# A change to a kernel

A Trainium2 kernel in raw Bass. Each change is traced through the code before it is run; then its result is given, and at the end why.

## The inputs

From the reference program:

~~~python
kernel_name = 'mk_lm_tower_d2_tok_ids1024_r4_1094bd'
~~~

The reference program's inputs, by name, type and shape:

~~~text
x: int32 [8, 256]
mask_BS_i1_0: int32 [8, 256]
L0_tok_emb: float32 [28, 256]
L0_tok_pca_lookup: float32 [28, 20]
L0_tok_proj_w: float32 [20, 256]
L0_tok_proj_b: float32 [256]
L0_tok_fus_w: float32 [512, 256]
L0_tok_fus_b: float32 [256]
L0_tok_ln_g: float32 [256]
L0_tok_ln_b: float32 [256]
L0_attn_wq: float32 [256, 256]
L0_attn_aq: float32 [16, 256]
L0_attn_bq: float32 [256, 16]
L0_attn_wk: float32 [256, 256]
L0_attn_ak: float32 [16, 256]
L0_attn_bk: float32 [256, 16]
L0_attn_wv: float32 [256, 256]
L0_attn_av: float32 [16, 256]
L0_attn_bv: float32 [256, 16]
L0_attn_wo: float32 [256, 256]
L0_attn_ao: float32 [16, 256]
L0_attn_bo: float32 [256, 16]
L0_ffn_w_gate: float32 [704, 256]
L0_ffn_w_up: float32 [704, 256]
L0_ffn_w_down: float32 [256, 704]
L1_attn_w_qkv: float32 [256, 3072]
L1_attn_b_qkv: float32 [3072]
L1_attn_w_out: float32 [1024, 256]
L1_attn_b_out: float32 [256]
L1_attn_ln_gamma: float32 [256]
L1_attn_ln_beta: float32 [256]
L1_ffn_Wqkv: float32 [6, 256, 3072]
L1_ffn_q_scale: float32 [6, 64]
L1_ffn_k_scale: float32 [6, 64]
L1_ffn_Wo: float32 [6, 1024, 256]
L1_ffn_ln_g: float32 [6, 256]
L1_ffn_ln_b: float32 [6, 256]
L1_ffn_W1: float32 [6, 256, 1364]
L1_ffn_b1: float32 [6, 1364]
L1_ffn_W2: float32 [6, 682, 256]
L1_ffn_b2: float32 [6, 256]
~~~

## The kernel

This version passes the check below. Parts that the changes do not touch are left out, as marked.

~~~python
from contextlib import ExitStack
import numpy as np
import concourse.bass as bass
from concourse import mybir
F32 = mybir.dt.float32
I32 = mybir.dt.int32
ALU = mybir.AluOpType
ACT = mybir.ActivationFunctionType
AX = mybir.AxisListType
P = 128
B, S, D = 8, 256, 256
KD = D // P
PAD = S + 1
SLOTS = B + 1
H, HD = 16, 64
INNER = H * HD
HG = 4
NG = H // HG
GW = HG * HD
QT = S // P
# ... lines 21 to 27 left out
BLK = 16
# ... lines 29 to 31 left out
def wait(eng, sem, value):
    if isinstance(value, int) and value <= 0:
        return
    eng.wait_ge(sem, value)
class Phase:
    def __init__(self, nc, name):
        self.nc, self.name, self.stack, self.sems = nc, name, ExitStack(), []
    def sb(self, name, shape, dt=F32):
        return self.stack.enter_context(self.nc.sbuf_tensor(f"{self.name}_{name}", shape, dt))
    def psum(self, name, shape, dt=F32):
        return self.stack.enter_context(self.nc.psum_tensor(f"{self.name}_{name}", shape, dt))
    def sem(self, name):
        s = self.stack.enter_context(self.nc.semaphore(f"{self.name}_{name}"))
        self.sems.append(s)
        return s
# ... lines 47 to 51 left out
def tokens(x, k, b, n=1, shift=False):
    v = x[:, k, :].rearrange("p (b t) -> p b t", t=PAD)
    at = 0 if shift and k == 1 else 1
    return v[:, bass.ds(b, n), at:at + S]
def layer_norm(nc, name, src, dst, ones, eps, shift=False, gamma=None, beta=None):
    ph = Phase(nc, name)
    sq = ph.sb("sq", [P, KD, B * S])
    std = ph.sb("std", [P, B * S])
    stats = ph.psum("stats", [P, B, 2, S])
    mean_ready, centred, squared = ph.sem("mean_ready"), ph.sem("centred"), ph.sem("squared")
    var_ready, std_ready, rstd_ready = ph.sem("var_ready"), ph.sem("std_ready"), ph.sem("rstd_ready")
    scaled = ph.sem("scaled")
    def psum_at(b, which):
        return stats[:, bass.ds(b, 1), which, :].rearrange("p a t -> p (a t)")
    with nc.Block() as block:
        @block.tensor
        def _(pe):
            with pe.Fori(0, B) as b:
                for k in range(KD):
                    mm = pe.matmul(psum_at(b, 0), ones[:, :], tokens(src, k, b, 1, shift).rearrange("p a t -> p (a t)"),
                                   start=(k == 0), stop=(k == KD - 1))
                mm.then_inc(mean_ready, 1)
            with pe.Fori(0, B) as b:
                pe.wait_ge(squared, b + 1)
                for k in range(KD):
                    mm = pe.matmul(psum_at(b, 1), ones[:, :], sq[:, k, bass.ds(b * S, S)],
                                   start=(k == 0), stop=(k == KD - 1))
                mm.then_inc(var_ready, 1)
        @block.scalar
        def _(act):
            with act.Fori(0, B) as b:
                act.wait_ge(centred, b + 1)
                for k in range(KD):
                    op = act.activation(sq[:, k, bass.ds(b * S, S)], tokens(dst, k, b).rearrange("p a t -> p (a t)"),
                                        ACT.Square)
                op.then_inc(squared, 1)
            with act.Fori(0, B) as b:
                act.wait_ge(var_ready, b + 1)
                act.activation(std[:, bass.ds(b * S, S)], psum_at(b, 1), ACT.Sqrt, bias=eps[:, :]).then_inc(std_ready, 1)
            if gamma is not None:
                with act.Fori(0, B) as b:
                    act.wait_ge(scaled, b + 1)
                    for k in range(KD):
                        view = tokens(dst, k, b).rearrange("p a t -> p (a t)")
                        act.activation(view, view, ACT.Identity, bias=beta[:, k:k + 1], scale=gamma[:, k:k + 1])
        @block.vector
        def _(dve):
            with dve.Fori(0, B) as b:
                dve.wait_ge(mean_ready, b + 1)
                for k in range(KD):
                    op = dve.tensor_tensor(tokens(dst, k, b).rearrange("p a t -> p (a t)"),
                                           tokens(src, k, b, 1, shift).rearrange("p a t -> p (a t)"),
                                           psum_at(b, 0), ALU.subtract)
                op.then_inc(centred, 1)
            with dve.Fori(0, B) as b:
                dve.wait_ge(std_ready, b + 1)
                s = std[:, bass.ds(b * S, S)]
                dve.reciprocal(s, s).then_inc(rstd_ready, 1)
                dve.wait_ge(rstd_ready, b + 1)
                for k in range(KD):
                    view = tokens(dst, k, b).rearrange("p a t -> p (a t)")
                    op = dve.tensor_tensor(view, view, s, ALU.mult)
                op.then_inc(scaled, 1)
    ph.close()
def attention(nc, name, kind, src, res, w_in, w_out, ident, mask, scale, keys, bias_in, bias_out,
              cos, sin, expo, loads):
# ... lines 118 to 124 stand in the diff
    q_t = ph.sb("q_t", [P, 2, 2, S])
    k_t = ph.sb("k_t", [P, 2, 2, S])
    v_sb = ph.sb("v_sb", [P, 2, QT, GW])
    probs = ph.sb("probs", [P, 4, QT, S])
# ... lines 129 to 144 stand in the diff
    score_full, score_free, max_ready = ph.sem("score_full"), ph.sem("score_free"), ph.sem("max_ready")
# ... lines 146 to 158 stand in the diff
        return [(kt, qt) for qt in range(QT) for kt in range(QT)
                if keys[qt][0] < (kt + 1) * P and keys[qt][1] > kt * P]
    with nc.Block() as block:
# ... lines 162 to 169 stand in the diff
                if part < 2:
                    for k in range(KD):
                        w = w_in[:, k, 0:2 * INNER].rearrange("p (s n) -> p s n", s=2)[:, :, g * GW:(g + 1) * GW]
                        mm = pe.matmul(bank, xs[:, k, part * P:(part + 1) * P], w, start=(k == 0), stop=(k == KD - 1))
                else:
                    for t in range(QT):
                        for k in range(KD):
                            mm = pe.matmul(bank[:, t * GW:(t + 1) * GW], xs[:, k, t * P:(t + 1) * P],
                                           w_in[:, k, 2 * INNER + g * GW:2 * INNER + (g + 1) * GW],
                                           start=(k == 0), stop=(k == KD - 1))
                mm.then_inc(proj_full, 1)
            def turn(src_tiles, fill):
                wait(pe, turn_free, fill)
# ... lines 183 to 194 stand in the diff
                    wait(pe, turn_free, k_fill(G) + 1)
                wait(pe, score_free, N - 1)
                r = slice((j % 2) * HD, (j % 2 + 1) * HD)
                for qt in range(QT):
                    a, z = keys[qt]
                    mm = pe.matmul(score_ps[:, j % 2, qt, a:z], q_t[r, g % 2, j // 2, qt * P:(qt + 1) * P],
                                   k_t[r, g % 2, j // 2, a:z], start=True, stop=True)
                mm.then_inc(score_full, 1)
            def turn_probs(N, j):
                wait(pe, exp_done, N + 1)
                wait(pe, pt_ready, N)
                for kt, qt in blocks():
                    mm = pe.transpose(probs_t_ps[:, kt, qt * P:(qt + 1) * P], probs[:, j, qt, kt * P:(kt + 1) * P], ident[:, :])
                mm.then_inc(pt_full, 1)
# ... lines 209 to 271 stand in the diff
            body(B, forward=False)
# ... lines 273 to 286 stand in the diff
                dst = (q_t, k_t)[which][:, g % 2, :, :]
                act.activation(dst, turn_ps[:, :, :], ACT.Copy).then_inc(turn_free, 1)
# ... lines 289 to 299 stand in the diff
                wait(act, val_done, N - 1)
                if len(blocks()) == QT * QT:
                    op = act.activation(probs_t[:, j % 2, :, :], probs_t_ps[:, :, :], ACT.Copy)
                else:
                    act.activation(probs_t[:, j % 2, 0, :], probs_t_ps[:, 0, :], ACT.Copy)
                    op = act.activation(probs_t[:, j % 2, 1, P:S], probs_t_ps[:, 1, P:S], ACT.Copy)
# ... lines 306 to 348 stand in the diff
            body(B, forward=False)
        @block.vector
        def _(dve):
            def maxima(N, j):
                wait(dve, score_full, N + 1)
                wait(dve, pt_full, N - 3)
                dve.sem_inc(dve_hold, 1)
                for qt in range(QT):
                    a, z = keys[qt]
                    op = dve.tensor_tensor_reduce(probs[:, j, qt, a:z], score_ps[:, j % 2, qt, a:z], mask[:, qt, a:z],
                                                  1.0, -3e38, ALU.add, ALU.max, row_max[:, j, qt:qt + 1])
                op.then_inc(score_free, 1)
# ... lines 361 to 382 stand in the diff
                    op = dve.tensor_tensor(view(qk_rot[:, t, :])[:, :, :, lo:lo + half], view(bank)[:, :, :, other:other + half],
# ... lines 384 to 467 stand in the diff
        @block.sync
        def _(sp):
            for n, (dst, source) in enumerate(loads):
                sp.dma_start(dst, source).then_inc(loaded, 16)
            wait(sp, loaded, 16 * len(loads))
    ph.close()
def feed_forward(nc, name, src, res, w1, b1, w2, b2, loads):
    ph = Phase(nc, name)
    CH = 2 * S
    gate = ph.sb("gate", [P, 2, CH])
    hid = ph.sb("hid", [P, FT, CH])
    up_ps = ph.psum("up_ps", [P, 2, 2, CH])
    down_ps = ph.psum("down_ps", [P, 2, KD, CH])
    up_full, gate_ready, hid_ready = ph.sem("up_full"), ph.sem("gate_ready"), ph.sem("hid_ready")
    down_full, res_done, loaded = ph.sem("down_full"), ph.sem("res_done"), ph.sem("loaded")
    width = [min(P, FF - m * P) for m in range(FT)]
    with nc.Block() as block:
        @block.tensor
        def _(pe):
            def up(c, m):
                wait(pe, hid_ready, FT * c + m - 1)
                for part in (0, 1):
                    for k in range(KD):
                        mm = pe.matmul(up_ps[0:width[m], m % 2, part, :].rearrange("p (b t) -> p b t", t=S),
                                       w1[:, k, part * FF + m * P:part * FF + m * P + width[m]],
                                       tokens(src, k, 2 * c, 2), start=(k == 0), stop=(k == KD - 1))
                mm.then_inc(up_full, 1)
            def down(c, parity, m):
                wait(pe, hid_ready, FT * c + m + 1)
                if m == 0:
                    wait(pe, res_done, c - 1)
                for n in range(KD):
                    mm = pe.matmul(down_ps[:, parity, n, :], w2[0:width[m], m, n * P:(n + 1) * P], hid[0:width[m], m, :],
                                   start=(m == 0), stop=(m == FT - 1))
                if m == FT - 1:
                    mm.then_inc(down_full, 1)
            def body(c, parity):
                for m in range(FT + 2):
                    if m < FT:
                        up(c, m)
                    if m >= 2:
                        down(c, parity, m - 2)
            body(0, 0)
            body(1, 1)
            with pe.Fori(1, B // 4) as c:
# ... lines 513 to 526 left out
        def _(dve):
            def add(c, parity):
                wait(dve, down_full, c + 1)
                for n in range(KD):
                    r = tokens(res, n, 2 * c, 2)
                    op = dve.scalar_tensor_tensor(r, down_ps[:, parity, n, :].rearrange("p (b t) -> p b t", t=S),
                                                  b2[:, n:n + 1], r, ALU.add, ALU.add)
                op.then_inc(res_done, 1)
            def body(c, parity):
                for m in range(FT):
# ... lines 537 to 540 left out
                    dve.scalar_tensor_tensor(hid[0:w, m, :], up_ps[0:w, m % 2, 0, :], b1[0:w, m:m + 1],
                                             gate[0:w, m % 2, :], ALU.add, ALU.mult).then_inc(hid_ready, 1)
                add(c, parity)
# ... lines 544 to 549 left out
        def _(sp):
            for dst, source in loads:
                sp.dma_start(dst, source).then_inc(loaded, 16)
            wait(sp, loaded, 16 * len(loads))
    ph.close()
def token_features(nc, consts, dram, emb, pca, proj, proj_b, fus, fus_b, dst, loads):
    ph = Phase(nc, "tok")
    CH = 2 * S
# ... lines 558 to 565 left out
    look_ps = ph.psum("look_ps", [P, KD + 1, CH])
    proj_ps = ph.psum("proj_ps", [P, KD, CH])
    fus_ps = ph.psum("fus_ps", [P, KD, CH])
    got_ids, loaded, zeroed, step = ph.sem("got_ids"), ph.sem("loaded"), ph.sem("zeroed"), ph.sem("step")
    looked, kept, windowed, projected = ph.sem("looked"), ph.sem("kept"), ph.sem("windowed"), ph.sem("projected")
    biased, fused, stored, added = ph.sem("biased"), ph.sem("fused"), ph.sem("stored"), ph.sem("added")
    chunk = lambda x, c: x[:, bass.ds(c * CH, CH)]
    with nc.Block() as block:
        @block.sync
        def _(sp):
            sp.dma_start(ids[:, :], dram["x"].unsqueeze(0).broadcast_to([V, B * S])).then_inc(got_ids, 16)
            sp.dma_start(mask_i[:, :], dram["mask"].unsqueeze(0).broadcast_to([PCA, B * S])).then_inc(got_ids, 16)
            for d, source in loads:
                sp.dma_start(d, source).then_inc(loaded, 16)
            wait(sp, loaded, 16 * len(loads))
        @block.vector
        def _(dve):
# ... lines 583 to 589 left out
            dve.tensor_tensor(length[:, :, :], mask[:, :, 0:S], mask[:, :, 1:S + 1], ALU.add).then_inc(step, 1)
            dve.wait_ge(step, 3)
            dve.tensor_tensor(length[:, :, :], length[:, :, :], mask[:, :, 2:S + 2], ALU.add).then_inc(step, 1)
# ... lines 593 to 595 left out
            dve.reciprocal(length[:, :, :], length[:, :, :]).then_inc(step, 1)
            dve.wait_ge(step, 6)
            with dve.Fori(0, B // 2) as c:
                two = lambda x, lo=0: x[:, bass.ds(c * 2, 2), lo:lo + S]
                dve.wait_ge(looked, c + 1)
                dve.tensor_tensor(two(masked, 1), look_ps[0:PCA, KD, :].rearrange("p (b t) -> p b t", t=S), two(mask, 1),
                                  ALU.mult).then_inc(added, 1)
                dve.wait_ge(added, 4 * c + 1)
                dve.tensor_tensor(two(window), two(masked, 0), two(masked, 1), ALU.add).then_inc(added, 1)
                dve.wait_ge(added, 4 * c + 2)
                dve.tensor_tensor(two(window), two(window), two(masked, 2), ALU.add).then_inc(added, 1)
                dve.wait_ge(added, 4 * c + 3)
                dve.tensor_tensor(two(window), two(window), two(length), ALU.mult).then_inc(added, 1)
# ... lines 609 to 611 left out
                for m in range(KD):
                    op = dve.tensor_scalar(tokens(dst, m, c * 2, 2), fus_ps[:, m, :].rearrange("p (b t) -> p b t", t=S),
# ... lines 614 to 625 left out
        def _(pe):
            def chunk_of(c):
# ... lines 628 to 632 left out
                for m in range(KD):
                    mm = pe.matmul(proj_ps[:, m, :], proj[:, m * P:(m + 1) * P],
                                   window[:, bass.ds(c * 2, 2), :].rearrange("p b t -> p (b t)"), start=True, stop=True)
                mm.then_inc(projected, 1)
                pe.wait_ge(biased, c + 1)
                wait(pe, stored, c)
                for m in range(KD):
                    for k in range(2 * KD):
                        mm = pe.matmul(fus_ps[:, m, :], fus[:, k, m * P:(m + 1) * P], comb[:, k, :],
                                       start=(k == 0), stop=(k == 2 * KD - 1))
                mm.then_inc(fused, 1)
# ... lines 644 to 648 left out
def merge_lora(nc, w_in, w_out, a_in, b_in, a_out, b_out):
    ph = Phase(nc, "lora")
    RANK = 16
    ps = ph.psum("ps", [P, 8, 512])
    full, done = ph.sem("full"), ph.sem("done")
# ... lines 654 to 657 left out
    with nc.Block() as block:
        @block.tensor
        def _(pe):
            for n, (w, a, b) in enumerate(pieces):
                wait(pe, done, n - 7)
                pe.matmul(ps[:, n % 8, 0:w.shape[1]], a, b, start=True, stop=True).then_inc(full, 1)
        @block.vector
        def _(dve):
            for n, (w, a, b) in enumerate(pieces):
                dve.wait_ge(full, n + 1)
                dve.scalar_tensor_tensor(w, ps[:, n % 8, 0:w.shape[1]], 1.0 / RANK, w, ALU.mult, ALU.add).then_inc(done, 1)
    ph.close()
class Quantiser:
    STEPS = 14
    def __init__(self, ph, rows, n):
        self.step = ph.sem("quant_step")
# ... lines 674 to 676 left out
        self.scale = ph.sb("scale", [P, rows * n // BLK])
        self.inverse = ph.sb("inverse", [P, rows * n // BLK])
    def __call__(self, dve, out, mag, sign, level, before):
        n = mag.shape[1]
        sc, inv = self.scale[:, 0:n // BLK], self.inverse[:, 0:n // BLK]
# ... lines 682 to 702 left out
def quantise_weights(nc, gate_t, up_t, down_t, dram, ident, loads):
    ph = Phase(nc, "qw")
# ... lines 705 to 707 left out
    got, abs_ready, sign_ready, ready = ph.sem("got"), ph.sem("abs_ready"), ph.sem("sign_ready"), ph.sem("ready")
    turned, kept, loaded, zeroed = ph.sem("turned"), ph.sem("kept"), ph.sem("loaded"), ph.sem("zeroed")
# ... lines 710 to 712 left out
    def turns(i):
        if i < 2:
            dst = (gate_t, up_t)[i]
# ... lines 716 to 724 left out
    with nc.Block() as block:
        @block.sync
        def _(sp):
# ... lines 728 to 734 left out
            for d, source in loads:
                sp.dma_start(d, source).then_inc(loaded, 16)
            wait(sp, loaded, 16 * len(loads))
# ... lines 738 to 746 left out
        def _(dve):
            dve.memset(raw[:, 0:2, full * D:QFT * D], 0.0).then_inc(zeroed, 1)
            for i in range(3):
# ... lines 750 to 755 left out
                for n_, (dst, tile, w) in enumerate(turns(i)):
                    dve.wait_ge(turned, f + n_ + 1)
                    dve.tensor_copy(dst, turn_ps[0:dst.shape[0], (f + n_) % 2, 0:dst.shape[1]]).then_inc(kept, 1)
# ... lines 759 to 769 left out
def quantised_feed_forward(nc, src, res, gate_t, up_t, down_t, ident, loads):
    ph = Phase(nc, "qff")
    HF = QF // 2
# ... lines 773 to 785 left out
    staged, x_turned, x_abs, x_sign, x_quant = (ph.sem(n) for n in ("staged", "x_turned", "x_abs", "x_sign", "x_quant"))
    xq_turned, xq_kept, gu_ready, silu_ready = (ph.sem(n) for n in ("xq_turned", "xq_kept", "gu_ready", "silu_ready"))
    h_ready, h_abs, h_sign, h_quant, hq_turned = (ph.sem(n) for n in ("h_ready", "h_abs", "h_sign", "h_quant", "hq_turned"))
    x_hold = ph.sem("x_hold")
    hq_kept, y_ready, added, loaded = (ph.sem(n) for n in ("hq_kept", "y_ready", "added", "loaded"))
    widths = [min(P, QF - t * P) for t in range(QFT)]
    PER = 2 * Quantiser.STEPS
    with nc.Block() as block:
        @block.sync
        def _(sp):
            for d, source in loads:
                sp.dma_start(d, source).then_inc(loaded, 16)
            wait(sp, loaded, 16 * len(loads))
        @block.gpsimd
        def _(pool):
            def stage(b):
                wait(pool, x_turned, 2 * b)
                for t in range(2):
                    for k in range(KD):
                        op = pool.tensor_copy(xs[:, t, k, :], tokens(src, k, b)[:, :, t * P:(t + 1) * P].rearrange("p a t -> p (a t)"))
                op.then_inc(staged, 1)
# ... lines 807 to 810 left out
        def _(pe):
            def turn_x(n, t, b):
                wait(pe, staged, b + 1)
                wait(pe, xq_kept, n)
                for k in range(KD):
                    mm = pe.transpose(x_ps[:, k * P:(k + 1) * P], xs[:, t, k, :], ident[:, :])
                mm.then_inc(x_turned, 1)
            def turn_xq(n):
                wait(pe, x_quant, n + 1)
                for k in range(KD):
                    mm = pe.transpose(x_ps[:, D + k * P:D + (k + 1) * P], xq[:, k * P:(k + 1) * P], ident[:, :])
                mm.then_inc(xq_turned, 1)
            def gate_up(n):
                wait(pe, xq_kept, n + 1)
                wait(pe, h_ready, n)
                for i, w in enumerate((gate_t, up_t)):
                    for half in range(2):
                        for k in range(KD):
                            mm = pe.matmul(gu_ps[:, 2 * i + half, 0:HF], xq_t[:, k, :], w[:, k, half * HF:(half + 1) * HF],
                                           start=(k == 0), stop=(k == KD - 1))
                mm.then_inc(gu_ready, 1)
            def down(n):
                wait(pe, h_quant, n + 1)
                wait(pe, hq_kept, n)
                for t in range(QFT):
                    w = widths[t]
                    mm = pe.transpose(h_ps[0:w, t // 4, (t % 4) * P:(t % 4 + 1) * P], hq[:, t * P:t * P + w], ident[:, :])
                mm.then_inc(hq_turned, 1)
                wait(pe, hq_kept, n + 1)
                wait(pe, added, n)
                for m in range(KD):
                    for t in range(QFT):
                        w = widths[t]
                        mm = pe.matmul(y_ps[:, m, :], down_t[0:w, t, m * P:(m + 1) * P], hq_t[0:w, t, :],
                                       start=(t == 0), stop=(t == QFT - 1))
                mm.then_inc(y_ready, 1)
# ... lines 847 to 898 left out
        def _(dve):
# ... lines 900 to 919 left out
            def add(n, t, b):
# ... lines 921 to 939 left out
def program(nc, dram, out):
    whole = ExitStack()
    def sb(name, shape, dt=F32):
        return whole.enter_context(nc.sbuf_tensor(name, shape, dt))
# ... lines 944 to 947 left out
    w_out = sb("w_out", [P, INNER // P, D])
# ... lines 949 to 961 left out
    loaded, pca_zeroed = start.sem("loaded"), start.sem("pca_zeroed")
# ... lines 963 to 967 left out
    with nc.Block() as block:
        @block.sync
        def _(sp):
            sp.wait_ge(pca_zeroed, 1)
            for dst, source in first:
                sp.dma_start(dst, source).then_inc(loaded, 16)
# ... lines 974 to 992 left out
    bias_in, bias_out = bias.sb("in", [P, 3 * INNER]), bias.sb("out", [P, KD])
# ... lines 994 to 1020 left out
    cos, sin = sb("cos", [P, QT, 2, HD]), sb("sin", [P, QT, 2, HD])
# ... lines 1022 to 1041 left out
        for dst, name in ((b1, "b1"), (b2, "b2"), (ln_g, "ln_g"), (ln_b, "ln_b")):
# ... lines 1043 to 1045 left out
    pre_loaded = pre.sem("loaded")
# ... lines 1047 to 1081 left out
def constants():
# ... lines 1083 to 1092 left out
    scale = (base[None, :] ** power[:, None]).astype(np.float32)
    scale = np.concatenate([scale, scale], -1)
    sign = np.where(np.arange(HD) < HD // 2, -1.0, 1.0)
    cos = np.stack([np.cos(freqs) * scale, np.cos(freqs) / scale], 1)
# ... lines 1097 to 1101 left out
        "cos": tiled(cos), "sin": tiled(sin),
# ... lines 1103 to 1146 left out
~~~

## The check

Each version is built for the chip and then run in the instruction-level simulator with its race detector on. The run must end, and the outputs must be finite and agree with the reference within bounds. A version can fail by a data race, a semaphore race, a deadlock, NaN or inf, wrong values, a read of memory that it has not written, or a refusal by the build. The simulator fills memory that was never written with NaN and refuses most reads of bytes that still belong to an earlier tile.

## Change 1, to the kernel above

~~~diff
--- before.py
+++ after.py
@@ -118,7 +118,7 @@
     ph = Phase(nc, name)
     rope = kind == "rope"
     xs = ph.sb("xs", [P, KD, S])
-    qk = ph.sb("qk", [P, QT, 2 * GW])
+    qk = ph.sb("qk", [P, 2, QT, 2 * GW])
     qk_rot = ph.sb("qk_rot", [P, QT, 2 * GW]) if rope else None
     sq = ph.sb("sq", [P, QT, 2 * GW]) if rope else None
     ssq = ph.sb("ssq", [P, QT, 2 * HG]) if rope else None
@@ -129,16 +129,15 @@
     probs_t = ph.sb("probs_t", [P, 2, QT, S])
     row_max = ph.sb("row_max", [P, 4, QT])
     neg_max = ph.sb("neg_max", [P, 4, QT])
-    row_sum = ph.sb("row_sum", [P, 2, QT * HG])
-    inv_sum = ph.sb("inv_sum", [P, QT * HG])
+    row_sum = ph.sb("row_sum", [P, 2, 2, QT * 2])
+    inv_sum = ph.sb("inv_sum", [P, 2, QT * 2])
     out = ph.sb("out", [P, QT, GW])
     out_t = ph.sb("out_t", [P, 2, S])
     proj_ps = ph.psum("proj_ps", [P, 2, 512])
     score_ps = ph.psum("score_ps", [P, 2, QT, S])
     probs_t_ps = ph.psum("probs_t_ps", [P, QT, S])
     turn_ps = ph.psum("turn_ps", [P, 2, S])
-    val_ps = ph.psum("val_ps", [P, QT, HG, HD])
-    out_ps = ph.psum("out_ps", [P, KD, S])
+    val_ps = ph.psum("val_ps", [P, 2, 512])
     xs_ready, proj_full, proj_free = ph.sem("xs_ready"), ph.sem("proj_full"), ph.sem("proj_free")
     sq_done, ssq_done, qk_ready, pool_step = ph.sem("sq_done"), ph.sem("ssq_done"), ph.sem("qk_ready"), ph.sem("pool_step")
     turn_full, turn_free = ph.sem("turn_full"), ph.sem("turn_free")
@@ -146,13 +145,25 @@
     exp_done, pt_full, pt_ready = ph.sem("exp_done"), ph.sem("pt_full"), ph.sem("pt_ready")
     val_done, inv_ready, out_ready = ph.sem("val_done"), ph.sem("inv_ready"), ph.sem("out_ready")
     dve_hold, pool_hold = ph.sem("dve_hold"), ph.sem("pool_hold")
-    wo_done, res_done, loaded, cleared = ph.sem("wo_done"), ph.sem("res_done"), ph.sem("loaded"), ph.sem("cleared")
+    loaded, cleared = ph.sem("loaded"), ph.sem("cleared")
     def q_fill(G):
         return 0 if isinstance(G, int) and G == 0 else 3 * G - 1
     def k_fill(G):
         return 1 if isinstance(G, int) and G == 0 else 3 * G
     def out_fill(G):
         return 3 * G + 4
+    def v_fill(G):
+        return 3 * G + 2 if isinstance(G, int) and G < 3 else 4 * G - 1
+    def qk_fill(G, t):
+        return 3 * G + t if isinstance(G, int) and G < 4 else 4 * G - 3 + t
+    def w_fill(G):
+        if isinstance(G, int) and G >= NG * B - 2:
+            return 4 * NG * B + 3 + G - (NG * B - 2)
+        return 4 * G + 12
+    def proj_bank(fill, steady):
+        return proj_ps[:, fill % 2 if isinstance(fill, int) else steady, :]
+    def pair_of(ps, pair):
+        return ps[:, pair, 0:QT * 2 * HD].rearrange("p (t h d) -> p t h d", t=QT, d=HD)
     def back(N, forward):
         return not isinstance(N, int) or (N >= 0 and (forward or N < HG * NG * B))
     def blocks():
@@ -162,8 +173,8 @@
         @block.tensor
         def _(pe):
             def project(G, g, part, batch):
-                f = 3 * G + part
-                bank = proj_ps[:, (3 * g + part) % 2, :]
+                f = v_fill(G) if part == 2 else qk_fill(G, part)
+                bank = proj_bank(f, (1, 0, 1)[part])
                 wait(pe, proj_free, f - 1)
                 if g == 0 and part == 0:
                     wait(pe, xs_ready, batch + 1)
@@ -183,12 +194,12 @@
                 for i, j, tile in src_tiles:
                     mm = pe.transpose(turn_ps[:, i, j * P:(j + 1) * P], tile, ident[:, :])
                 mm.then_inc(turn_full, 1)
-            def turn_qk(G, which):
+            def turn_qk(G, g, which):
                 if rope:
                     wait(pe, qk_ready, 2 * G + 2)
                 else:
-                    wait(pe, proj_free, 3 * G + 2)
-                turn([(i, t, qk[:, t, which * GW + i * P:which * GW + (i + 1) * P]) for i in range(2) for t in range(QT)],
+                    wait(pe, proj_free, qk_fill(G, 1) + 1)
+                turn([(i, t, qk[:, g % 2, t, which * GW + i * P:which * GW + (i + 1) * P]) for i in range(2) for t in range(QT)],
                      (q_fill, k_fill)[which](G))
             def scores(N, G, g, j):
                 if j == 0:
@@ -209,63 +220,64 @@
             def values(N, G, g, j):
                 wait(pe, pt_ready, N + 1)
                 if j == 0:
-                    wait(pe, proj_free, 3 * G + 3)
-                    wait(pe, out_ready, G)
+                    wait(pe, proj_free, v_fill(G) + 1)
+                if j % 2 == 0:
+                    wait(pe, out_ready, 2 * G + j // 2 - 1)
                 for qt in range(QT):
                     kts = [kt for kt, q in blocks() if q == qt]
                     for kt in kts:
-                        mm = pe.matmul(val_ps[:, qt, j, :], probs_t[:, j % 2, kt, qt * P:(qt + 1) * P],
+                        mm = pe.matmul(pair_of(val_ps, j // 2)[:, qt, j % 2, :], probs_t[:, j % 2, kt, qt * P:(qt + 1) * P],
                                        v_sb[:, g % 2, kt, j * HD:(j + 1) * HD], start=(kt == kts[0]), stop=(kt == kts[-1]))
                 mm.then_inc(val_done, 1)
             def turn_out(G):
-                wait(pe, out_ready, G + 1)
+                wait(pe, out_ready, 2 * G + 2)
                 turn([(i, t, out[:, t, i * P:(i + 1) * P]) for i in range(2) for t in range(QT)], out_fill(G))
-            def project_out(G, b, g):
+            def project_out(G, g):
+                f = w_fill(G)
                 wait(pe, turn_free, out_fill(G) + 1)
-                if g == 0:
-                    wait(pe, res_done, b)
-                for k in range(2):
-                    for m in range(KD):
-                        mm = pe.matmul(out_ps[:, m, :], w_out[:, 2 * g + k, m * P:(m + 1) * P], out_t[:, k, :],
-                                       start=(g == 0 and k == 0 and m == 0), stop=(g == NG - 1 and k == 1),
-                                       skip_group_check=True)
-                mm.then_inc(wo_done, 1)
+                wait(pe, proj_free, f - 1)
+                for m in range(KD):
+                    for k in range(2):
+                        mm = pe.matmul(proj_bank(f, 0)[:, m * S:(m + 1) * S], w_out[:, 2 * g + k, m * P:(m + 1) * P],
+                                       out_t[:, k, :], start=(k == 0), stop=(k == 1))
+                mm.then_inc(proj_full, 1)
             def body(b, forward=True):
                 for g in range(NG):
                     G = NG * b + g
-                    gn, gp = (g + 1) % NG, (g - 1) % NG
+                    gn, gp, gq = (g + 1) % NG, (g - 1) % NG, (g + 2) % NG
                     for j in range(HG):
                         N = HG * G + j
-                        if forward and j == 3:
-                            turn_qk(G + 1, 0)
-                        elif forward:
+                        if forward and j < 3:
                             scores(N + 1, G, g, j + 1)
                         if back(N - 1, forward):
                             turn_probs(N - 1, (j - 1) % HG)
-                        if j == 3 and back(HG * (G - 1), forward):
-                            project_out(G - 1, b if g else b - 1, gp)
+                        if j == 0 and forward:
+                            project(G + 1, gn, 2, b + (g + 1) // NG)
+                        if j == 1 and back(HG * (G - 2), forward):
+                            project_out(G - 2, gq)
+                        if j == 2:
+                            if back(HG * (G - 1), forward):
+                                turn_out(G - 1)
+                            if forward:
+                                project(G + 2, gq, 0, b + (g + 2) // NG)
                         if j == 3 and forward:
-                            turn_qk(G + 1, 1)
+                            turn_qk(G + 1, gn, 0)
+                            project(G + 2, gq, 1, b + (g + 2) // NG)
+                            turn_qk(G + 1, gn, 1)
                         if back(N - 2, forward):
                             values(N - 2, G if j >= 2 else G - 1, g if j >= 2 else gp, (j - 2) % HG)
-                        if j == 2 and back(HG * (G - 1), forward):
-                            turn_out(G - 1)
                         if j == 3 and forward:
                             scores(N + 1, G + 1, gn, 0)
-                        if forward and j == 0:
-                            project(G + 1, gn, 2, b + (gn == 0))
-                        if forward and j == 3:
-                            project(G + 2, (g + 2) % NG, 0, b + (g + 2) // NG)
-                            project(G + 2, (g + 2) % NG, 1, b + (g + 2) // NG)
                     if not forward:
+                        project_out(G - 1, gp)
                         break
             for part in range(3):
                 project(0, 0, part, 0)
-            turn_qk(0, 0)
-            turn_qk(0, 1)
-            scores(0, 0, 0, 0)
             project(1, 1, 0, 0)
             project(1, 1, 1, 0)
+            turn_qk(0, 0, 0)
+            turn_qk(0, 0, 1)
+            scores(0, 0, 0, 0)
             body(0)
             with pe.Fori(1, B) as b:
                 body(b)
@@ -273,14 +285,15 @@
         @block.scalar
         def _(act):
             def stage(b):
-                wait(act, proj_full, 3 * NG * b)
+                wait(act, proj_full, 4 * NG * b - 4)
                 for k in range(KD):
                     op = act.activation(xs[:, k, :], tokens(src, k, b, 1, rope).rearrange("p a t -> p (a t)"), ACT.Copy)
                 op.then_inc(xs_ready, 1)
             def square(G, g, t):
-                wait(act, proj_full, 3 * G + t + 1)
+                f = qk_fill(G, t)
+                wait(act, proj_full, f + 1)
                 wait(act, ssq_done, 2 * (G - 1) + t + 1)
-                act.activation(sq[:, t, :], proj_ps[:, (3 * g + t) % 2, :], ACT.Square).then_inc(sq_done, 1)
+                act.activation(sq[:, t, :], proj_bank(f, 1 - t), ACT.Square).then_inc(sq_done, 1)
             def keep_qk(G, g, which):
                 wait(act, turn_full, (q_fill, k_fill)[which](G) + 1)
                 wait(act, score_full, HG * (G - 1))
@@ -289,11 +302,11 @@
             def exps(N, G, g, j):
                 wait(act, max_ready, N + 1)
                 if j == 0:
-                    wait(act, out_ready, G - 1)
+                    wait(act, out_ready, 2 * G - 2)
                 for qt in range(QT):
                     a, z = keys[qt]
                     op = act.activation(probs[:, j, qt, a:z], probs[:, j, qt, a:z], ACT.Exp, bias=neg_max[:, j, qt:qt + 1],
-                                        scale=scale, accum_out=row_sum[:, g % 2, qt * HG + j:qt * HG + j + 1])
+                                        scale=scale, accum_out=row_sum[:, g % 2, j // 2, 2 * qt + j % 2:2 * qt + j % 2 + 1])
                 op.then_inc(exp_done, 1)
             def keep_probs_t(N, j):
                 wait(act, pt_full, N + 1)
@@ -306,43 +319,42 @@
                 op.then_inc(pt_ready, 1)
             def keep_out_t(G):
                 wait(act, turn_full, out_fill(G) + 1)
-                wait(act, wo_done, G)
+                if not (isinstance(G, int) and G == 0):
+                    wait(act, proj_full, w_fill(G - 1) + 1)
                 act.activation(out_t[:, :, :], turn_ps[:, :, :], ACT.Copy).then_inc(turn_free, 1)
             def body(b, forward=True):
                 for g in range(NG):
                     G = NG * b + g
-                    gn = (g + 1) % NG
+                    gn, gq = (g + 1) % NG, (g + 2) % NG
                     for j in range(HG):
                         N = HG * G + j
-                        if forward and j == 3:
-                            keep_qk(G + 1, gn, 0)
+                        if forward and j == 1 and g == NG - 2:
+                            stage(b + 1)
                         if back(N - 1, forward):
                             keep_probs_t(N - 1, (j - 1) % HG)
-                        if forward and j == 3:
-                            keep_qk(G + 1, gn, 1)
                         if j == 2 and back(HG * (G - 1), forward):
-                            if forward:
+                            keep_out_t(G - 1)
+                        if forward:
+                            if j < 3:
                                 exps(N + 1, G, g, j + 1)
-                            keep_out_t(G - 1)
-                        elif forward:
-                            exps(N + 1, G if j < 3 else G + 1, g if j < 3 else gn, (j + 1) % HG)
-                        if forward and j == 1 and g == NG - 2:
-                            stage(b + 1)
-                        if forward and rope and j == 3:
-                            square(G + 2, (g + 2) % NG, 0)
-                            square(G + 2, (g + 2) % NG, 1)
+                            if rope and j == 2:
+                                square(G + 2, gq, 0)
+                            if j == 3:
+                                keep_qk(G + 1, gn, 0)
+                                if rope:
+                                    square(G + 2, gq, 1)
+                                keep_qk(G + 1, gn, 1)
+                                exps(N + 1, G + 1, gn, 0)
                     if not forward:
                         break
             stage(0)
             if rope:
-                square(0, 0, 0)
-                square(0, 0, 1)
+                for G in (0, 1):
+                    square(G, G, 0)
+                    square(G, G, 1)
             keep_qk(0, 0, 0)
             keep_qk(0, 0, 1)
             exps(0, 0, 0, 0)
-            if rope:
-                square(1, 1, 0)
-                square(1, 1, 1)
             body(0)
             with act.Fori(1, B) as b:
                 body(b)
@@ -361,22 +373,24 @@
                 wait(dve, score_free, N + 1)
                 dve.tensor_scalar(neg_max[:, j, :], row_max[:, j, :], -scale, None, ALU.mult).then_inc(max_ready, 1)
             def turn_heads(G, g, t):
-                bank = proj_ps[:, (3 * g + t) % 2, :]
+                f = qk_fill(G, t)
+                bank = proj_bank(f, 1 - t)
                 if not rope:
-                    wait(dve, proj_full, 3 * G + t + 1)
-                    wait(dve, turn_full, k_fill(G - 1) + 1)
+                    wait(dve, proj_full, f + 1)
+                    if not (isinstance(G, int) and G < 2):
+                        wait(dve, turn_full, k_fill(G - 2) + 1)
                     w = bias_in[:, 0:2 * INNER].rearrange("p (s n) -> p s n", s=2)[:, :, g * GW:(g + 1) * GW]
-                    dve.tensor_tensor(qk[:, t, :].rearrange("p (s n) -> p s n", s=2), bank.rearrange("p (s n) -> p s n", s=2),
+                    dve.tensor_tensor(qk[:, g % 2, t, :].rearrange("p (s n) -> p s n", s=2), bank.rearrange("p (s n) -> p s n", s=2),
                                       w, ALU.add).then_inc(proj_free, 1)
                     return
                 wait(dve, sq_done, 2 * G + t + 1)
                 wait(dve, qk_ready, 2 * (G - 1) + t + 1)
                 dve.tensor_reduce(ssq[:, t, :], sq[:, t, :].rearrange("p (h d) -> p h d", d=HD), AX.X, ALU.add).then_inc(ssq_done, 1)
-                if not (isinstance(G, int) and G == 0):
-                    wait(dve, turn_full, k_fill(G - 1) + 1)
+                if not (isinstance(G, int) and G < 2):
+                    wait(dve, turn_full, k_fill(G - 2) + 1)
                 view = lambda x: x.rearrange("p (s h d) -> p s h d", s=2, h=HG)
                 table = lambda x, lo, hi: x[:, t, :, lo:hi].unsqueeze(2).broadcast_to([P, 2, HG, hi - lo])
-                dve.tensor_tensor(view(qk[:, t, :]), view(bank), table(cos, 0, HD), ALU.mult)
+                dve.tensor_tensor(view(qk[:, g % 2, t, :]), view(bank), table(cos, 0, HD), ALU.mult)
                 half = HD // 2
                 for lo in (0, half):
                     other = half - lo
@@ -384,84 +398,96 @@
                                            table(sin, lo, lo + half), ALU.mult)
                 op.then_inc(proj_free, 1)
             def keep_v(G, g):
-                wait(dve, proj_full, 3 * G + 3)
+                wait(dve, proj_full, v_fill(G) + 1)
                 wait(dve, val_done, HG * (G - 1))
                 dst = v_sb[:, g % 2, :, :]
-                bank = proj_ps[:, (3 * g + 2) % 2, :].rearrange("p (t n) -> p t n", t=QT)
+                bank = proj_bank(v_fill(G), 1).rearrange("p (t n) -> p t n", t=QT)
                 if rope:
                     op = dve.tensor_copy(dst, bank)
                 else:
                     w = bias_in[:, 2 * INNER + g * GW:2 * INNER + (g + 1) * GW].unsqueeze(1).broadcast_to([P, QT, GW])
                     op = dve.tensor_tensor(dst, bank, w, ALU.add)
                 op.then_inc(proj_free, 1)
-            def norm(G, g):
-                wait(dve, val_done, HG * G + HG)
-                dve.reciprocal(inv_sum[:, :], row_sum[:, g % 2, :]).then_inc(inv_ready, 1)
-                wait(dve, turn_full, out_fill(G - 1) + 1 if not isinstance(G, int) or G else 0)
-                dve.wait_ge(inv_ready, G + 1)
-                dve.tensor_tensor(out[:, :, :].rearrange("p t (h d) -> p (t h) d", d=HD),
-                                  val_ps[:, :, :, :].rearrange("p t h d -> p (t h) d"),
-                                  inv_sum[:, :].unsqueeze(2).broadcast_to([P, QT * HG, HD]), ALU.mult).then_inc(out_ready, 1)
-            def residual(b):
-                wait(dve, wo_done, NG * b + NG)
+            def norm(G, g, pair):
+                wait(dve, val_done, HG * G + 2 * pair + 2)
+                dve.reciprocal(inv_sum[:, pair, :], row_sum[:, g % 2, pair, :]).then_inc(inv_ready, 1)
+                if not (isinstance(G, int) and G == 0):
+                    wait(dve, turn_full, out_fill(G - 1) + 1)
+                dve.wait_ge(inv_ready, 2 * G + pair + 1)
+                dst = out[:, :, pair * P:(pair + 1) * P].rearrange("p t (h d) -> p t h d", d=HD)
+                inv = inv_sum[:, pair, :].rearrange("p (t h) -> p t h", h=2).unsqueeze(3).broadcast_to([P, QT, 2, HD])
+                dve.tensor_tensor(dst, pair_of(val_ps, pair), inv, ALU.mult).then_inc(out_ready, 1)
+            def residual(G, g, b):
+                f = w_fill(G)
+                wait(dve, proj_full, f + 1)
+                if g:
+                    wait(dve, proj_free, w_fill(G - 1) + 1)
                 for m in range(KD):
-                    r = tokens(res, m, b).rearrange("p a t -> p (a t)")
-                    op = dve.scalar_tensor_tensor(r, out_ps[:, m, :], bias_out[:, m:m + 1], r, ALU.add, ALU.add)
-                op.then_inc(res_done, 1)
+                    r, y = tokens(res, m, b).rearrange("p a t -> p (a t)"), proj_bank(f, 0)[:, m * S:(m + 1) * S]
+                    if g == 0:
+                        op = dve.scalar_tensor_tensor(r, y, bias_out[:, m:m + 1], r, ALU.add, ALU.add)
+                    else:
+                        op = dve.tensor_tensor(r, y, r, ALU.add)
+                op.then_inc(proj_free, 1)
             def body(b, forward=True):
                 for g in range(NG):
                     G = NG * b + g
-                    gn, gp = (g + 1) % NG, (g - 1) % NG
+                    gn, gp, gq = (g + 1) % NG, (g - 1) % NG, (g + 2) % NG
                     for j in range(HG):
                         N = HG * G + j
-                        if j == 3 and g == 0 and back(HG * (G - 1), forward):
-                            residual(b - 1)
+                        if j == 3 and forward:
+                            turn_heads(G + 2, gq, 1)
+                            norm(G, g, 0)
                         if forward:
                             maxima(N + 1, (j + 1) % HG)
-                            if j == 3:
-                                turn_heads(G + 2, (g + 2) % NG, 0)
-                                turn_heads(G + 2, (g + 2) % NG, 1)
-                        if forward and j == 0:
-                            keep_v(G + 1, gn)
-                        if j == 1 and back(HG * (G - 1), forward):
-                            norm(G - 1, gp)
+                        if j == 1:
+                            if back(HG * (G - 1), forward):
+                                norm(G - 1, gp, 1)
+                            if forward:
+                                keep_v(G + 1, gn)
+                            if back(HG * (G - 2), forward):
+                                residual(G - 2, gq, b + (g - 2) // NG)
+                        if j == 2 and forward:
+                            turn_heads(G + 2, gq, 0)
                     if not forward:
+                        residual(G - 1, gp, b - 1)
                         break
             op = dve.memset(probs[:, :, :, :], 0.0)
             op.then_inc(cleared, 1)
             turn_heads(0, 0, 0)
             turn_heads(0, 0, 1)
             keep_v(0, 0)
+            turn_heads(1, 1, 0)
+            turn_heads(1, 1, 1)
             wait(dve, cleared, 1)
             maxima(0, 0)
-            turn_heads(1, 1, 0)
-            turn_heads(1, 1, 1)
             body(0)
             with dve.Fori(1, B) as b:
                 body(b)
             body(B, forward=False)
         @block.gpsimd
         def _(pool):
-            def scale_heads(G, t):
+            def scale_heads(G, g, t):
                 step = 3 * (2 * G + t)
                 wait(pool, ssq_done, 2 * G + t + 1)
                 pool.sem_inc(pool_hold, 1)
                 pool.tensor_scalar(ssq[:, t, :], ssq[:, t, :], 1e-24, None, ALU.max).then_inc(pool_step, 1)
                 pool.wait_ge(pool_step, step + 1)
                 pool.tensor_tensor(ssq[:, t, :], ssq[:, t, :], expo[:, :], ALU.pow).then_inc(pool_step, 1)
-                wait(pool, proj_free, 3 * G + t + 1)
-                pool.tensor_tensor(qk[:, t, :], qk[:, t, :], qk_rot[:, t, :], ALU.add).then_inc(pool_step, 1)
+                wait(pool, proj_free, qk_fill(G, t) + 1)
+                pool.tensor_tensor(qk[:, g % 2, t, :], qk[:, g % 2, t, :], qk_rot[:, t, :], ALU.add).then_inc(pool_step, 1)
                 pool.wait_ge(pool_step, step + 3)
-                view = qk[:, t, :].rearrange("p (h d) -> p h d", d=HD)
+                view = qk[:, g % 2, t, :].rearrange("p (h d) -> p h d", d=HD)
                 pool.tensor_tensor(view, view, ssq[:, t, :].unsqueeze(2).broadcast_to([P, 2 * HG, HD]), ALU.mult)\
                     .then_inc(qk_ready, 1)
             def body(b):
                 for g in range(NG):
-                    scale_heads(NG * b + g + 1, 0)
-                    scale_heads(NG * b + g + 1, 1)
+                    scale_heads(NG * b + g + 2, (g + 2) % NG, 0)
+                    scale_heads(NG * b + g + 2, (g + 2) % NG, 1)
             if rope:
-                scale_heads(0, 0)
-                scale_heads(0, 1)
+                for G in (0, 1):
+                    scale_heads(G, G, 0)
+                    scale_heads(G, G, 1)
                 body(0)
                 with pool.Fori(1, B) as b:
                     body(b)
~~~

### Trace

1. The diff by hunk.
 - Buffers: `qk` gains a `g % 2` slot. `row_sum` and `inv_sum` are split by head pair. `val_ps` becomes `[P, 2, 512]`, and `out_ps`, `wo_done` and `res_done` go.
 - New index helpers: `v_fill`, `qk_fill`, `w_fill`, `proj_bank`, `pair_of`.
 - Tensor queue: `project`, `turn_qk`, `values`, `turn_out` and `project_out` are renumbered, and `body` and the prologue are reordered. `project_out` now fills `proj_ps`.
 - Scalar queue: `stage`, `square`, `exps`, `keep_out_t` and the order.
 - Vector queue: `turn_heads`, `keep_v`, `norm` per pair, `residual` per group, and the order.
 - Pool queue: `scale_heads` runs one group further ahead.

2. PSUM room. `proj_ps` takes 2 banks, `score_ps` 2×2×256 fp32 = 2, `probs_t_ps` 1, `turn_ps` 1, `val_ps` 2: eight of eight. SBUF grows by 2×512×4 = 4096 B for `qk`; the other resized tensors keep their sizes. The total rests on lines left out, so it cannot be formed.

3. Do the fill numbers match PE issue order? NG = 4, B = 8.
 - Prologue: `project(0,0,part,0)` gives 0, 1, 2; `project(1,1,0/1,0)` gives 3, 4.
 - G=0: v(1)=5, qk(2)=6, 7. G=1: v(2)=8, qk(3)=9, 10.
 - G=2: `v_fill(3)`=11, `w_fill(0)`=12, qk(4)=13, 14. G=3: 15, 16, 17, 18.
 - G=31: v(32)=127, w(29)=128, qk(33)=129, 130.
 - Tail, G=32: `project_out(30)` gives 4·32+3 = 131, then `project_out(31)` gives 132.
 The sequence has no gap or repeat.

4. Does the vector queue free in that order? Prologue: `turn_heads(0)` twice, `keep_v(0,0)`, `turn_heads(1)` twice: 0 to 4. In `body`, j=1 frees v(G+1) then w(G-2), j=2 frees qk0(G+2), j=3 frees qk1(G+2); the tail frees 131, 132. The order agrees, so `wait(pe, proj_free, f - 1)` means fills up to f-2, the same bank's last, are free.

5. Could the run-time `steady` bank differ from fill parity? 4G-3 is odd (1), 4G-2 even (0), 4G-1 odd (1), 4G+12 even (0). The code passes `(1, 0, 1)[part]`, `1 - t`, `1` and `0`. Loop trips have G ≥ 4, so the early integer formulas are not needed there; tail fills 131 and 132 use true parity on both PE and DVE.

6. Scalar `square` also reads a projection bank. Could PE overwrite it, or the vector engine collide with it? `turn_heads` waits `sq_done, 2 * G + t + 1` before reading the bank and increments `proj_free` only afterwards. Both hazards close there. The Trainium skill's PSUM page says engines must be kept apart by bank and quadrant.

7. `val_ps`: can `norm` read a bank that PE writes? `values` at even j waits `out_ready, 2 * G + j // 2 - 1`. For G=5: j=0 needs 9, which is `norm(4, 0)`; j=2 needs 10, which is `norm(4, 1)`. `norm(G, g, 0)` waits `val_done` 4G+2, after which PE writes pair 1 in the other bank until the next group's wait. The column group for each `(qt, j)` finishes before the next `start`, so the bank-wide clear of `first_mm` loses no open sum.

8. `project_out` puts two m groups in one bank. The loop is now m outside, k inside: m=0 is complete before m=1's `start=(k == 0)` clears bits and not data. The vector engine then adds each group's partial into `res`, with the bias only for `g == 0`. For g=1, `residual(G - 2, gq, b + (g - 2) // NG)` gives group 3 of batch b-1; for g=2, group 0 of batch b. Tail: G=30 gives index 2, batch 7; G=31 gives index 3, batch 7. Every group is added once.

9. In-place `res` reads follow the previous group's writes. The Trainium skill's vector page warns that same-engine reads after writes need a semaphore. `wait(dve, proj_free, w_fill(G - 1) + 1)` closes it; at G=30 it is 129, w(29)'s own count, and at G=31 it is 132.

10. `out_t`: `keep_out_t(G)` waits `proj_full, w_fill(G - 1) + 1`, so the projection reading the old copy has finished. At G=31 this is 132, issued by PE in tail j=1 before `turn_out(31)` in j=2. `turn_ps` fills run 0, 1, 2, 3, 4 (out 0), 5, 6, 7, and scalar drains follow the same order.

11. `out`: `norm(G, g, 0)` at j=3 waits for `turn_out(G-1)`, issued at PE j=2. `norm(G-1, gp, 1)` at j=1 waits for `turn_out(G-2)`, issued a group before. `inv_ready` counts 2G+pair+1, matching two reciprocals per group. Column `2 * qt + j % 2` of `row_sum` matches the `(t h)` view. `exps` waits `out_ready, 2 * G - 2`, so both norms of G-2 have read that slot.

12. `qk[:, g % 2]`: reuse by G follows G-2, and `k_fill(G - 2) + 1` waits for its second turn; G=2 gives 2. `qk_rot` and `ssq` stay single, and `qk_ready, 2 * (G - 1) + t + 1` holds the vector engine until Pool is done. Pool waits `qk_fill(G, t) + 1` before reading `qk`, and three `pool_step` increments match `step = 3 * (2 * G + t)`.

13. `xs`: `stage(b)` waits 16b-4. The last reader of batch 0 is v(3), fill 11, so count 12 is exact. Stage runs at g=2, j=1 on the scalar queue; v(G+1) is issued at j=0 and the next batch's part 0 at j=2.

14. Can the new order lock? At j=2 PE issues scores(4G+3), then `turn_out(G-1)`, which needs `norm(G-1, gp, 1)` at DVE j=1, which needs values(4G-1) at PE j=1. `project(G+2, gq, 0)` needs `keep_v` at DVE j=1, needing the same values. ACT j=2 drains `turn_out`, does `exps(4G+3)`, whose maximum DVE takes before `turn_heads(G+2, gq, 0)`, then `square`.
 At j=3 PE turns q, projects part 1, then turns k; ACT keeps q, squares, keeps k. DVE `turn_heads` needs that square, then `norm(G, g, 0)` needs values(4G+1), which precede scores(4G+4) on PE. `maxima` follows. No cycle appears. In the prologue, `project(1,1,1,0)` needs three frees, all ahead of any turn.

15. New operands: the pair view of PSUM is one tensor input and `inv_sum` is SBUF, which is legal for VectorE. Pool touches only SBUF.

16. The riskiest access is `project_out` into shared `proj_ps`, closed by `wait(pe, proj_free, f - 1)` with the matching free order of step 4. The remaining exposure is the 4 KiB of SBUF, whose total is left out. The forecast is that the version passes.

Verdict before the run: it passes the check (chance of passing: 85 in 100).

### Result

The version passed the check.

## Why change 1 passed

A near version failed with a data race:

~~~text
PsumBankConflict: PSUM bank conflict (core 0): PE WRITE(attn0_val_ps) and the earlier DVE READ(attn0_val_ps) both use PSUM bank 6, partitions 0-31, and nothing orders them: the earlier instruction is DVE instruction #171 and engine PE is only synchronized with DVE instructions through #168.
Prior Instruction I-2315 : DVE TensorTensor wait:S[attn0_inv_ready]>=1 out=[dt.float32@attn0_out_set:[[512, 128], [256, 2], [1, 128]]] in=[dt.float32@attn0_val_ps_set:[[512, 128], [1, 256]], dt.float32@attn0_inv_sum_set:[[8, 128], [1, 4], [0, 64]]] op=AluOpType.mult  update:S[attn0_out_ready]++1
[cut]
~~~

From that version to this one (the hunks that bear on the fault; 13 others are left out):

~~~diff
--- before.py
+++ after.py
@@ -138,6 +138,5 @@
     probs_t_ps = ph.psum("probs_t_ps", [P, QT, S])
     turn_ps = ph.psum("turn_ps", [P, 2, S])
-    val_ps = ph.psum("val_ps", [P, 2, QT, 2, HD])
-    out_ps = ph.psum("out_ps", [P, KD, S])
+    val_ps = ph.psum("val_ps", [P, 2, 512])
     xs_ready, proj_full, proj_free = ph.sem("xs_ready"), ph.sem("proj_full"), ph.sem("proj_free")
     sq_done, ssq_done, qk_ready, pool_step = ph.sem("sq_done"), ph.sem("ssq_done"), ph.sem("qk_ready"), ph.sem("pool_step")
@@ -154,4 +153,16 @@
     def out_fill(G):
         return 3 * G + 4
+    def v_fill(G):
+        return 3 * G + 2 if isinstance(G, int) and G < 3 else 4 * G - 1
+    def qk_fill(G, t):
+        return 3 * G + t if isinstance(G, int) and G < 4 else 4 * G - 3 + t
+    def w_fill(G):
+        if isinstance(G, int) and G >= NG * B - 2:
+            return 4 * NG * B + 3 + G - (NG * B - 2)
+        return 4 * G + 12
+    def proj_bank(fill, steady):
+        return proj_ps[:, fill % 2 if isinstance(fill, int) else steady, :]
+    def pair_of(ps, pair):
+        return ps[:, pair, 0:QT * 2 * HD].rearrange("p (t h d) -> p t h d", t=QT, d=HD)
     def back(N, forward):
         return not isinstance(N, int) or (N >= 0 and (forward or N < HG * NG * B))
@@ -216,5 +227,5 @@
                     kts = [kt for kt, q in blocks() if q == qt]
                     for kt in kts:
-                        mm = pe.matmul(val_ps[:, j // 2, qt, j % 2, :], probs_t[:, j % 2, kt, qt * P:(qt + 1) * P],
+                        mm = pe.matmul(pair_of(val_ps, j // 2)[:, qt, j % 2, :], probs_t[:, j % 2, kt, qt * P:(qt + 1) * P],
                                        v_sb[:, g % 2, kt, j * HD:(j + 1) * HD], start=(kt == kts[0]), stop=(kt == kts[-1]))
                 mm.then_inc(val_done, 1)
@@ -404,11 +417,17 @@
                 dst = out[:, :, pair * P:(pair + 1) * P].rearrange("p t (h d) -> p t h d", d=HD)
                 inv = inv_sum[:, pair, :].rearrange("p (t h) -> p t h", h=2).unsqueeze(3).broadcast_to([P, QT, 2, HD])
-                dve.tensor_tensor(dst, val_ps[:, pair, :, :, :], inv, ALU.mult).then_inc(out_ready, 1)
-            def residual(b):
-                wait(dve, wo_done, NG * b + NG)
+                dve.tensor_tensor(dst, pair_of(val_ps, pair), inv, ALU.mult).then_inc(out_ready, 1)
+            def residual(G, g, b):
+                f = w_fill(G)
+                wait(dve, proj_full, f + 1)
+                if g:
+                    wait(dve, proj_free, w_fill(G - 1) + 1)
                 for m in range(KD):
-                    r = tokens(res, m, b).rearrange("p a t -> p (a t)")
-                    op = dve.scalar_tensor_tensor(r, out_ps[:, m, :], bias_out[:, m:m + 1], r, ALU.add, ALU.add)
-                op.then_inc(res_done, 1)
+                    r, y = tokens(res, m, b).rearrange("p a t -> p (a t)"), proj_bank(f, 0)[:, m * S:(m + 1) * S]
+                    if g == 0:
+                        op = dve.scalar_tensor_tensor(r, y, bias_out[:, m:m + 1], r, ALU.add, ALU.add)
+                    else:
+                        op = dve.tensor_tensor(r, y, r, ALU.add)
+                op.then_inc(proj_free, 1)
             def body(b, forward=True):
                 for g in range(NG):
~~~

The easiest place to break was `val_ps`. `norm(G, g, 0)` needs only `val_done` 4G+2, so DVE reads pair 0 while PE may start pair 1. `values` at j=2 waits `out_ready, 2 * G + j // 2 - 1`, which for G=0 is 0, so no wait is emitted.

Safety therefore rests on `val_ps = ph.psum("val_ps", [P, 2, 512])`: 512 fp32 fill a 2 KiB bank, so each pair has its own, reached through `pair_of`.

The near version had `[P, 2, QT, 2, HD]`, 512 fp32 in all, so both pairs lay in one bank. Its message matches: DVE #171, waiting `attn0_inv_ready>=1` and reading 256 contiguous elements, fits `norm(0, 0, 0)`. The PE write into bank 6 is likely `values` for j=2, though the message does not name that instruction.

The deciding rule is in the message and the Trainium skill's PSUM page: order engines by bank and quadrant, not by address. Removing `out_ps`, one bank, makes room: 2+2+1+1+2 = 8. Its work moves to `proj_ps`, renumbered by `w_fill`.

The kernel before the change also kept `val_ps` in one bank, but there `norm` waited for all four heads and `wait(pe, out_ready, G)` held the next group.

On a chip. No chip run of this version is shown, and a pass in the simulator leaves that open.

The trace in hindsight. The forecast was right. Step 7 decided it, with step 2's count of two banks for `val_ps`: it places pair 1 "in the other bank", exactly what the near version lacked. Recounting agrees: fills end at 131 and 132, `stage(1)` needs 12, and G=5 needs `out_ready` 9 then 10. Step 16 named `project_out` as riskiest; its bank reuse is closed too, but the near run failed in `val_ps`. The pass settles the SBUF room left open in step 2, which depended on omitted lines, and the deadlock doubt of step 14 in the simulator.

To carry over. When a PSUM tile is split so that one engine drains one half while TensorE fills the other, count the bytes of each half and check that each starts its own 2 KiB bank, unless a wait orders the two or they lie in different quadrants.
